# A change to a kernel

A Trainium2 kernel in raw Bass. Each change is traced through the code before it is run; then its result is given, and at the end why.

## The inputs

From the reference program:

~~~python
kernel_name = 'mk_gps_d1_gnn_r8_b77f11'
~~~

The reference program's inputs, by name, type and shape:

~~~text
x: float32 [1250, 768]
src: int32 [41250]
dst: int32 [41250]
L0_gnn_W1: float32 [768, 2048]
L0_gnn_att_src1: float32 [4, 512]
L0_gnn_att_dst1: float32 [4, 512]
L0_gnn_b1: float32 [2048]
L0_gnn_W2: float32 [2048, 768]
L0_gnn_att_src2: float32 [1, 768]
L0_gnn_att_dst2: float32 [1, 768]
L0_gnn_b2: float32 [768]
L0_mix_qkv_w: float32 [2304, 768]
L0_mix_qkv_b: float32 [2304]
L0_mix_proj_w: float32 [768, 768]
L0_mix_proj_b: float32 [768]
L0_mix_rf: float32 [256, 96]
L0_ffn_Wg: float32 [768, 4]
L0_ffn_bg: float32 [4]
L0_ffn_Wge: float32 [4, 768, 8]
L0_ffn_bge: float32 [4, 8]
L0_ffn_W1: float32 [32, 768, 384]
L0_ffn_b1: float32 [32, 384]
L0_ffn_W2: float32 [32, 384, 768]
L0_ffn_b2: float32 [32, 768]
~~~

## The kernel

This version passes the check below. Parts that the changes do not touch are left out, as marked.

~~~python
from contextlib import ExitStack
import concourse.bass as bass
from concourse import mybir
F32 = mybir.dt.float32
F16 = mybir.dt.float16
BF16 = mybir.dt.bfloat16
I32 = mybir.dt.int32
ALU = mybir.AluOpType
ACT = mybir.ActivationFunctionType
AX = mybir.AxisListType
N = 1250
NT = 10
P = N // NT
D = 768
KD = D // 128
# ... lines 16 to 18 left out
KF = F1 // 128
# ... lines 20 to 26 left out
EG = 3
EGP = EROWS // EG
# ... lines 29 to 31 left out
SLO = 314
PADNODE = NW * WIN - 1
BIG = 1.0e30
MH = 8
MD = D // MH
# ... lines 37 to 40 left out
NB = 4
FM = 384
KM = FM // 128
SLOT = 128
MAXT = (4 * N + NE * (SLOT - 1)) // SLOT + NE // 4
AHEAD = 3
MAX_AT = 5
XR = 4
NTAB = MAXT + AHEAD + 1
SLOPE = 0.2
# ... lines 51 to 54 left out
        self.eng, self.sem, self.base, self.i, self.per, self.j = eng, sem, 0, 0, 0, 0
# ... lines 56 to 69 left out
    def sem(self, name):
        self.sems.append(self.nc.alloc_semaphore(name=name))
        return self.sems[-1]
# ... lines 73 to 77 left out
def rows_dma(eng, dst, src, sem):
    eng.dma_start(dst[0:PM], src[0:PM]).then_inc(sem, 16)
    eng.dma_start(dst[PM:P], src[PM:P]).then_inc(sem, 16)
def sb(nc, st, name, shape, dt=F32):
    return st.enter_context(nc.sbuf_tensor(name, shape, dt))
def pb(nc, st, name, shape, dt=F32):
    return st.enter_context(nc.psum_tensor(name, shape, dt))
# ... lines 85 to 93 left out
    x_loaded = [cx.sem(f"norm_x_loaded{t}") for t in range(NT)]
# ... lines 95 to 98 left out
    blank, loaded, iotas, key_ready, turned, span_ready, span_max, copied = (
        cx.sem("edge_" + s) for s in
        ("blank", "loaded", "iotas", "key_ready", "turned", "span_ready", "span_max", "copied"))
# ... lines 102 to 125 left out
        row = sb(nc, st, "edge_row", [EGP, EG])
# ... lines 127 to 134 left out
        block = st.enter_context(nc.Block(no_gpsimd_drain=True))
# ... lines 136 to 142 left out
        def _(sp):
            sp.wait_ge(blank, 2)
            load_edges(sp, di, dst)
            for t in range(0, NT, 2):
                rows_dma(sp, xa[:, t, :], x[t * P:(t + 1) * P, :], x_loaded[t])
            sp.dma_start(rfT[0:MD, :], rf_dram).then_inc(rf_loaded, 16)
            load_next(sp)
# ... lines 150 to 292 left out
def numerator(nc, cx, tag, half, rfT, qT, kv, attn, load_next):
    HH, A, HT = MH // 2, MD + 1, NT // 2
# ... lines 295 to 301 left out
        block = st.enter_context(nc.Block(no_gpsimd_drain=True))
        @block.sync
        def _(sp):
            load_next(sp)
# ... lines 306 to 328 left out
        def _(act):
            act.sem_inc(exped, 6)
            with act.Fori(0, HH // 2) as i:
                for b in range(2):
                    act.wait_ge(num, i * 4 + (2 * b + 2))
                    for j in range(6):
                        m, c = j // CH, j % CH
                        act.wait_ge(feat, i * 12 + (6 * b + j + 1))
                        act.activation(phiq[b][:, m, CHO[c]:CHO[c] + CHW[c]], F[j][:, 0:CHW[c]],
                                       ACT.Exp).then_inc(exped, 1)
# ... lines 339 to 355 left out
    (loaded, turned, copied_a, copied_d, projected, summed, biased) = (
        cx.sem("proj_" + s) for s in ("loaded", "turned", "copied_a", "copied_d", "projected", "summed", "biased"))
    a2_loaded, wa2_step = cx.sem("proj_a2_loaded"), cx.sem("proj_wa2_step")
    stores = [cx.sem(f"proj_stores{b}") for b in range(XR)]
    KC = 4
    w2_loaded = [cx.sem(f"proj_w2_loaded{c}") for c in range(KF // KC)]
# ... lines 362 to 364 left out
        junk = sb(nc, st, "proj_junk", [128, 2, D])
# ... lines 366 to 368 left out
        Y = [[pb(nc, st, f"proj_Y{b}{j}", [P, 384]) for j in range(2)] for b in range(2)]
        block = st.enter_context(nc.Block(no_gpsimd_drain=True))
# ... lines 371 to 390 left out
        def _(pe):
            def turn(t):
                b = t % 2
                if t >= 2:
                    pe.wait_ge(copied_a, t - 1)
                    pe.wait_ge(copied_d, t - 1)
                for k in range(KD):
                    last = pe.transpose(TP[b][k // 3][:, k % 3, :], attn[:, t, k * 128:(k + 1) * 128], ident[0:P, 0:P])
                last.then_inc(turned, 1)
            def project(t):
                b = t % 2
                pe.wait_ge(copied_a, t + 1)
                pe.wait_ge(copied_d, t + 1)
                for j in range(2):
                    if t >= 2:
                        pe.wait_ge(summed, 2 * (t - 2) + (j + 1))
                    for k in range(KD):
                        last = pe.matmul(Y[b][j][:], aT[b][:, k, :], w[:, k, j * 384:(j + 1) * 384],
                                         start=(k == 0), stop=(k == KD - 1))
                    last.then_inc(projected, 1)
            turn(0)
            turn(1)
            pe.wait_ge(w_loaded, 16)
            for t in range(NT):
                project(t)
                if t + 2 < NT:
                    turn(t + 2)
        @block.scalar
        def _(act):
            for t in range(NT):
                act.wait_ge(turned, t + 1)
                if t >= 2:
                    act.wait_ge(projected, 2 * (t - 1))
                act.activation(aT[t % 2][:, 0:3, :], TP[t % 2][0][:], ACT.Copy).then_inc(copied_a, 1)
# ... lines 425 to 465 left out
    HW = D // 2
    for c in range(3):
        cols = slice(c * D + half * HW, c * D + (half + 1) * HW)
        sp.dma_start(w[:, :, c, :], wqkvT[:, cols].rearrange("(k p) n -> p k n", p=128)).then_inc(w_loaded[c], 16)
        sp.dma_start(brow[:, c, :], qkv_b[cols].partition_broadcast(128)).then_inc(b_loaded, 16)
def mix_half_phase(nc, cx, half, rfT, rf_loaded, xnT, ident, w, brow, w_loaded, b_loaded, attn, gnn_w1, a_src, a_dst,
                   wa, keyT, sloT, spans, counting, ct_dram, load_next):
    HH = MH // 2
    HW = HH * MD
    A = MD + 1
# ... lines 476 to 484 left out
    hot, used, counted, s_evac = (cx.sem(tag + "count_" + s) for s in ("hot", "used", "counted", "s_evac"))
# ... lines 486 to 489 left out
    KH = KD // 2
# ... lines 491 to 497 left out
            junk = sb(nc, st1, tag + "junk", [128, 2, C1])
# ... lines 499 to 534 left out
            def _(pool):
                pool.memset(zero[:], 0.0).then_inc(consts, 1)
                pool.memset(vs[:], 1.0).then_inc(consts, 1)
# ... lines 538 to 711 left out
def first_layer_phase(nc, cx, W1, xnT, wa, ident, al, alT_dram, ct_dram, c_dram, mask_dram, mT_dram, h):
    HC, HK, HT = C1 // 2, KD // 2, NT // 2
# ... lines 714 to 716 left out
    J = 2 * H1
# ... lines 718 to 721 left out
    s_ready, t_ready, x_done, x_kept, p2_done, p5_done, p4_done, p3_done, c11, c22, c21, c12 = (
        cx.sem("first_" + s) for s in
        ("s_ready", "t_ready", "x_done", "x_kept", "p2_done", "p5_done", "p4_done", "p3_done", "c11_added", "c22_added",
         "c21_added", "c12_added"))
    rows_loaded, looped, masked, maxed, turned, copied, m_ready, m_turned, m_copied, m_stored, consts = (
        cx.sem("mask_" + s) for s in ("rows_loaded", "looped", "masked", "maxed", "turned", "copied", "m_ready",
                                      "m_turned", "m_copied", "m_stored", "consts"))
    w_loaded = [cx.sem(f"first_w_loaded{b}") for b in range(2)]
# ... lines 730 to 733 left out
    with ExitStack() as st:
        w = [sb(nc, st, f"gnn_w1_{b}", [128, KD, C1]) for b in range(2)]
        S1, S2, S4 = (sb(nc, st, f"first_S{i}", [128, HK, TOK]) for i in (1, 2, 4))
        WT = [[sb(nc, st, f"first_W{b}{i}", [128, HK, HC]) for i in (1, 2, 4)] for b in range(2)]
# ... lines 738 to 740 left out
        junk = sb(nc, st, "mask_junk", [P, N])
        alT, mT = junk[0:J, :], junk[0:H1, :]
        rows = h[:, H1 - 1, :, :].rearrange("p t c -> p (t c)")[:, 0:H1 * N].rearrange("p (h n) -> p h n", n=N)
        large = sb(nc, st, "mask_large", [P, 1])
        big = sb(nc, st, "mask_big", [P, NT, H1])
        m = sb(nc, st, "mask_m", [P, NT, H1])
        X = [pb(nc, st, f"first_X{b}", [P, 512]) for b in range(2)]
        Y2, Y5, Y4 = (pb(nc, st, f"first_Y{i}", [P, 512]) for i in (2, 5, 4))
# ... lines 749 to 751 left out
        B = lambda hd, i, j: w[hd % 2][:, i * HK:(i + 1) * HK, j * HC:(j + 1) * HC]
        S3 = xnT[:, 0:HK, TOK:N]
        C = lambda n, i, j: h[0:P, n // HT, n % HT + i * HT, j * HC:(j + 1) * HC]
        block = st.enter_context(nc.Block(no_gpsimd_drain=True))
        @block.sync
        def _(sp):
            def load_w(hd):
                sp.dma_start(w[hd % 2][:], W1.rearrange("(k p) n -> p k n", p=128)[:, :, hd * C1:(hd + 1) * C1]
                             ).then_inc(w_loaded[hd % 2], 16)
# ... lines 761 to 841 left out
            def tile_of(n, add, done, i, j, bank):
                dve.wait_ge(done, n + 1)
                if (i, j) != (1, 0):
                    dve.wait_ge(x_kept, 3 * n + {(0, 0): 1, (1, 1): 3, (0, 1): 2}[i, j])
                old = C(n, 1, 0) if (i, j) == (1, 1) else C(n, i, j)
                dve.tensor_tensor(C(n, i, j), bank[:, 0:HC], old, ALU.add).then_inc(add, 1)
# ... lines 848 to 882 left out
        def _(act):
            def keep(n, i, j, use):
                act.wait_ge(x_done, 3 * n + use)
                act.activation(C(n, i, j), X[n % 2][:, 0:HC], ACT.Copy).then_inc(x_kept, 1)
# ... lines 887 to 921 left out
        def _(pe):
            def product(bank, stationary, moving, fresh, done):
                for k in range(HK):
                    last = pe.matmul(bank[:, 0:HC], stationary(k), moving[:, k, :], start=fresh and k == 0,
                                     stop=k == HK - 1, skip_group_check=True)
                last.then_inc(done, 1)
            def first(n):
                hd, t = n // HT, n % HT
                if t == 0:
                    pe.wait_ge(w_loaded[hd % 2], 16 * (hd // 2 + 1))
                if n >= 2:
                    pe.wait_ge(x_kept, 3 * (n - 1))
                product(X[n % 2], lambda k: xnT[:, k, t * P:(t + 1) * P], B(hd, 0, 0), True, x_done)
            def second(n):
                hd, t = n // HT, n % HT
                if n >= 1:
                    pe.wait_ge(c11, n)
                product(Y2, lambda k: xnT[:, HK + k, t * P:(t + 1) * P], B(hd, 1, 0), True, p2_done)
            def sixth(n):
                hd, t = n // HT, n % HT
                if n == 0:
                    pe.wait_ge(s_ready, 2)
                pe.wait_ge(t_ready, 4 * hd + 2)
                pe.wait_ge(x_kept, 3 * n + 1)
                product(X[n % 2], lambda k: S2[:, k, t * P:(t + 1) * P], WT[hd % 2][1], False, x_done)
            def fifth(n):
                hd, t = n // HT, n % HT
                if n >= 1:
                    pe.wait_ge(c12, n)
                product(Y5, lambda k: S1[:, k, t * P:(t + 1) * P], WT[hd % 2][0], True, p5_done)
            def seventh(n):
                hd, t = n // HT, n % HT
                if n == 0:
                    pe.wait_ge(s_ready, 3)
                pe.wait_ge(t_ready, 4 * hd + 3)
                pe.wait_ge(x_kept, 3 * n + 2)
                product(X[n % 2], lambda k: S3[:, k, t * P:(t + 1) * P], B(hd, 0, 1), False, x_done)
            def fourth(n):
                hd, t = n // HT, n % HT
                pe.wait_ge(t_ready, 4 * hd + 4)
                if n >= 1:
                    pe.wait_ge(c21, n)
                product(Y4, lambda k: xnT[:, HK + k, (HT + t) * P:(HT + t + 1) * P], WT[hd % 2][2], True, p4_done)
            def third(n):
                hd, t = n // HT, n % HT
                if n == 0:
                    pe.wait_ge(s_ready, 4)
                pe.wait_ge(c22, n + 1)
                product(Y5, lambda k: S4[:, k, t * P:(t + 1) * P], B(hd, 1, 1), False, p3_done)
            def turn(t):
# ... lines 972 to 976 left out
                for j in range(3):
# ... lines 978 to 980 left out
                    last.then_inc(turned, 1)
# ... lines 982 to 992 left out
            for n in range(PAIRS):
# ... lines 994 to 1004 left out
                third(n)
                if n == MAX_PAIR:
                    pe.wait_ge(copied, NT)
                    pe.wait_ge(m_ready, 1)
                    for j in range(3):
# ... lines 1010 to 1016 stand in the diff
         "b_loaded"))
    rows_loaded = [cx.sem(f"gat1_rows_loaded{b}") for b in range(2)]
    c_loaded = [cx.sem(f"gat1_c_loaded{b}") for b in range(2)]
    stored = [cx.sem(f"gat1_stored{b}") for b in range(2)]
    HC = C1 // 2
    HT16 = 16 * NT // 2
    with ExitStack() as st:
# ... lines 1024 to 1027 left out
        wt = [sb(nc, st, f"gat1_wt{b}", [P, NT, P]) for b in range(2)]
        cnt = [sb(nc, st, f"gat1_cnt{b}", [P, NT, P]) for b in range(2)]
        rden = [sb(nc, st, f"gat1_rden{b}", [P, 1]) for b in range(2)]
# ... lines 1031 to 1033 left out
        Z = [[pb(nc, st, f"gat1_Z{b}{j}", [P, HC + j]) for j in range(2)] for b in range(2)]
        T = [pb(nc, st, f"gat1_T{b}", [128, 4, P]) for b in range(2)]
        block = st.enter_context(nc.Block(no_gpsimd_drain=True))
# ... lines 1037 to 1043 left out
        def _(sp):
            sp.dma_start(brow[:], b1.partition_broadcast(128)).then_inc(b_loaded, 16)
            def load_rows(hd, b):
                sp.dma_start(rows[b][:, 0, :], alT_dram[bass.ds(hd + H1, 1), :].partition_broadcast(128)
                             ).then_inc(rows_loaded[b], 16)
                sp.dma_start(rows[b][:, 1, :], mT_dram[bass.ds(hd, 1), :].partition_broadcast(128)
                             ).then_inc(rows_loaded[b], 16)
            load_rows(0, 0)
            def body(hd, b, first, last):
                if not last:
                    if not first:
                        sp.wait_ge(e_ready, hd * NT)
                    load_rows(hd + 1, 1 - b)
# ... lines 1057 to 1063 stand in the diff
                made = [0]
                def step(ins):
                    made[0] += 1
                    ins.then_inc(dve_step, 1)
                    dve.wait_ge(dve_step, before + made[0])
# ... lines 1069 to 1073 left out
            def scores(hd, t, hb):
                b, g = t % 2, hd * NT + t
                step = steps(2 * g if isinstance(g, int) and g < 2 else g * STEPS - 6)
                if t == 0:
                    dve.wait_ge(rows_loaded[hb], (hd - hb) * 16 + 32)
# ... lines 1079 to 1084 left out
                dve.tensor_tensor(e[b][:], u[:], rows[hb][0:P, 1:2, t * P:(t + 1) * P].to_broadcast([P, NT, P]),
                                  ALU.subtract).then_inc(e_ready, 1)
            def weights(hd, t):
# ... lines 1088 to 1091 left out
                dve.tensor_tensor(wt[b][:], e[b][:], cnt[b][:], ALU.mult).then_inc(w_ready, 1)
# ... lines 1093 to 1127 left out
        def _(act):
# ... lines 1129 to 1151 left out
            for b in range(2):
                act.wait_ge(stored[b], H1 * HT16)
        @block.tensor
        def _(pe):
            pe.sem_inc(agg, 2)
            pe.sem_inc(turned, 2)
# ... lines 1158 to 1167 left out
            def turn(hd, t):
# ... lines 1169 to 1173 left out
                last.then_inc(turned, 1)
            aggregate(0, 0)
            def body(hd, hb, first, last):
                for t in range(NT):
                    if t + 1 < NT:
                        aggregate(hd, t + 1)
                    elif not last:
# ... lines 1181 to 1318 stand in the diff
    def put(self, ins):
        self.n += 1
        ins.then_inc(self.sem, 1)
        return self.n
    def after(self, n):
        self.eng.wait_ge(self.sem, n)
def gat2_route_phase(nc, cx, al2, m2T_dram, c_dram, h2, x1, x_loaded, rows_t, rows_loaded, wg, wge, bg, bge, xn2_dram,
                     out, ident, b2s, b2_loaded, b2_dram, comb, cT, codes, posm, etab, offs, total, ntile, tstart,
                     load_experts, out_stored):
    BATCHES = ((0, 4), (4, 7), (7, 10))
    EARLY = 5
# ... lines 1330 to 1336 stand in the diff
        ("m_loaded", "e_ready", "exp_done", "w_ready", "agg", "summed", "dve_step"))
    c_loaded = [cx.sem(f"gat2_c_loaded{b}") for b in range(2)]
    (stats_done, sqrt_done, scale_ready, xn_ready, turned, t_evac, w_loaded, lg_done, lg_added, zeroed, zstored) = (
        cx.sem("rn_" + s) for s in
        ("stats_done", "sqrt_done", "scale_ready", "xn_ready", "turned", "t_evac", "w_loaded", "lg_done", "lg_added",
# ... lines 1342 to 1348 left out
    with ExitStack() as st:
# ... lines 1350 to 1352 left out
        wt = [sb(nc, st, f"gat2_wt{b}", [P, NT, P]) for b in range(2)]
        cnt = [sb(nc, st, f"gat2_cnt{b}", [P, NT, P]) for b in range(2)]
        rden = [sb(nc, st, f"gat2_rden{b}", [P, 1]) for b in range(2)]
# ... lines 1356 to 1393 left out
        Z = [[pb(nc, st, f"gat2_Z{b}{j}", [P, CW[j]]) for j in range(2)] for b in range(2)]
# ... lines 1395 to 1400 left out
        block = st.enter_context(nc.Block(no_gpsimd_drain=True))
# ... lines 1402 to 1468 left out
        def _(dve):
            steps = Steps(dve, dve_step)
            def step(ins):
                steps.after(steps.put(ins))
            def scores(t):
# ... lines 1474 to 1483 left out
                dve.tensor_tensor(e[b][:], u[:], rows_m[0:P, t * P:(t + 1) * P].unsqueeze(1).to_broadcast([P, NT, P]),
                                  ALU.subtract).then_inc(e_ready, 1)
            def weights(t):
# ... lines 1487 to 1490 left out
                    dve.wait_ge(agg, t - 1)
                dve.tensor_tensor(wt[b][:], e[b][:], cnt[b][:], ALU.mult).then_inc(w_ready, 1)
# ... lines 1493 to 1502 stand in the diff
                    last = dve.bn_stats(stats[:, t, g, :], x1[:, t, g * 384:(g + 1) * 384])
                step(last)
                step(dve.bn_aggr(mv[:, t, :], stats[:, t, :, :]))
                dve.tensor_scalar(veps[:, t:t + 1], mv[:, t, 1:2], EPS, None, ALU.add).then_inc(stats_done, 1)
            def scale(t):
# ... lines 1508 to 1512 left out
            def logits(t):
                if t == 0:
                    dve.wait_ge(w_loaded, 64)
# ... lines 1516 to 1533 left out
            def select(k):
# ... lines 1535 to 1562 left out
                for t in range(lo, hi):
                    ins = dve.tensor_tensor(cum[:, t + 1, :], cum[:, t, :],
# ... lines 1565 to 1723 left out
        def _(pe):
            uses, given = [0], [0]
            def aggregate(t, j):
                b = t % 2
                if j == 0:
                    pe.wait_ge(w_ready, t + 1)
# ... lines 1730 to 1736 stand in the diff
            def turn(t):
                pe.wait_ge(xn_ready, t + 1)
# ... lines 1739 to 1743 left out
                last.then_inc(turned, 1)
            def logits(t):
                pe.wait_ge(t_evac, use_of(t) + 1)
                if t == 0:
                    pe.wait_ge(w_loaded, 64)
# ... lines 1749 to 1755 left out
            def turn_gates(k):
# ... lines 1757 to 1760 left out
                pe.transpose(T[0][0:NE * (hi - lo), 0, :], comb[:, lo * NG:hi * NG, :].rearrange("p a e -> p (a e)"),
                             ident[0:P, 0:P]).then_inc(turned, 1)
# ... lines 1763 to 1822 left out
def load_expert(eng, W1, W2, weights, w_loaded, e, b):
    w1, w2 = weights
    eng.dma_start(w1[b], W1[e, :, :, :].rearrange("o p k n -> p (o k) n")).then_inc(w_loaded[b], 16)
    eng.dma_start(w2[b], W2[e, :, :, :].rearrange("o p k n -> p (o k) n")).then_inc(w_loaded[b], 16)
def expert_phase(nc, cx, W1, W2, weights, early, b1T, w_loaded, b1_loaded, xn2_dram, out, out_stored, x1, comb, cT, b2s,
# ... lines 1828 to 1838 left out
    w1, w2 = weights
    SLOTS = 4
    with ExitStack() as st:
# ... lines 1842 to 1850 left out
        X = sb(nc, st, "ex_X", [SLOT, D])
        xT = sb(nc, st, "ex_xT", [128, KD, SLOT])
        hT = sb(nc, st, "ex_hT", [128, KM, SLOT])
# ... lines 1854 to 1859 left out
        block = st.enter_context(nc.Block(no_gpsimd_drain=True))
# ... lines 1861 to 1869 left out
        def _(sp):
# ... lines 1871 to 1876 left out
            with sp.Fori(1, NE // NB) as i:
                for b in range(NB):
                    done = sp.value_load(tstart[0:1, bass.ds(i * NB + (b + 1 - NB), 1)], min_val=1, max_val=MAXT)
# ... lines 1880 to 1942 left out
            def second(n):
                slot = slot_of(dve, n)
                dve.wait_ge(added, n * 16)
                dve.tensor_scalar(idS[:], ids[:, slot], 1.0, None, ALU.mult).then_inc(idS_ready, 1)
                dve.wait_ge(gemm2, n + 1)
                dve.tensor_scalar(y[:, 0:384], PY[0][:], gate[:, slot], None, ALU.mult).then_inc(y_d, 1)
# ... lines 1949 to 1967 left out
        def _(act):
# ... lines 1969 to 1971 left out
            def first(n):
                e = expert_of(act, n)
                act.wait_ge(gemm2, n)
                for m in range(KM):
                    act.wait_ge(gemm1, n * KM + (m + 1))
                    act.activation(hT[:, m, :], PH[m][:], ACT.Gelu, bias=b1T[:, bass.ds(act.snap(e * KM + m), 1)]
                                   ).then_inc(h_gelu, 1)
            def second(n):
                slot = slot_of(act, n)
                act.wait_ge(idx_ready, n + 1)
                act.wait_ge(added, n * 16)
                act.wait_ge(gemm2, n + 1)
                act.activation(y[:, 384:768], PY[1][:], ACT.Copy, scale=gate[:, slot]).then_inc(y_a, 1)
# ... lines 1985 to 1998 left out
        def _(pe):
# ... lines 2000 to 2018 left out
            def first(n, b):
                pe.wait_ge(xT_d, n + 1)
                pe.wait_ge(xT_a, n + 1)
                for m in range(KM):
                    pe.wait_ge(h_gelu, n * KM + (m + 1))
                    for k in range(KD):
                        last = pe.matmul(PH[m][:], w1[b][:, k, m * 128:(m + 1) * 128], xT[:, k, :],
                                         start=(k == 0), stop=(k == KD - 1))
                    last.then_inc(gemm1, 1)
            def second(n, b):
                pe.wait_ge(y_d, n)
                pe.wait_ge(y_a, n + 1)
                pe.wait_ge(h_gelu, n * KM + 2 * KM)
                for j in range(2):
                    for k in range(KM):
                        last = pe.matmul(PY[j][:], hT[:, k, :], w2[b][:, k, j * 384:(j + 1) * 384],
                                         start=(k == 0), stop=(k == KM - 1))
                last.then_inc(gemm2, 1)
# ... lines 2037 to 2078 left out
def build(nc, ins, out):
    x = ins["x"]
    dram = lambda name, *shape: nc.dram_tensor(name, shape, F32).ap()
    with ExitStack() as st:
        cx = Ctx(nc)
        x1_dram = dram("x1_dram", N, D)
        alT_dram = dram("alT_dram", 2 * H1, N)
        mT_dram = dram("mT_dram", H1, N)
        al2T_dram = dram("al2T_dram", 2, N)
        m2T_dram = dram("m2T_dram", 1, N)
        ct_dram = dram("ct_dram", NW * 128, SLO)
# ... lines 2090 to 2099 stand in the diff
                sloT = sb(nc, st2, "sloT", [128, EROWS])
                spans = sb(nc, st2, "spans", [1, 2 * NW], I32)
                attn = sb(nc, st2, "attn", [P, NT, D])
                w_qkv = sb(nc, st2, "mix_w", [128, KD, 3, D // 2])
                b_qkv = sb(nc, st2, "mix_brow", [128, 3, D // 2])
# ... lines 2105 to 2127 left out
                proj_phase(nc, cx, attn, w_proj, proj_loaded, ins["L0_mix_proj_b"], ins["L0_gnn_b2"], x, xr,
                           xr_loaded, x1_dram, ident, ins["L0_gnn_W2"], ins["L0_gnn_att_src2"], ins["L0_gnn_att_dst2"], wa2)
            cx.clear()
            al = sb(nc, st1, "al", [P, NT, 2 * H1])
            h = sb(nc, st1, "h", [128, H1, NT, C1 + 1])
# ... lines 2133 to 2140 stand in the diff
        etab = sb(nc, st, "etab", [1, NTAB], I32)
        offs = sb(nc, st, "offs", [P, NTAB])
        total = sb(nc, st, "total", [1, 1], I32)
        ntile = sb(nc, st, "ntile", [1, NE], I32)
        tstart = sb(nc, st, "tstart", [1, NE], I32)
        comb = sb(nc, st, "comb", [P, NT * NG, EPG])
# ... lines 2147 to 2153 stand in the diff
        ex_w1 = [shared[:, b * (W1C + W2C):b * (W1C + W2C) + W1C].rearrange("p (k n) -> p k n", n=FM)
                 for b in range(EARLY)]
        ex_w2 = [shared[:, b * (W1C + W2C) + W1C:(b + 1) * (W1C + W2C)].rearrange("p (k n) -> p k n", n=D)
                 for b in range(EARLY)]
        def load_experts(eng):
            eng.dma_start(b1T[:], ins["L0_ffn_b1"]).then_inc(b1_loaded, 16)
            for b in range(EARLY):
# ... lines 2161 to 2173 stand in the diff
                             load_experts, out_stored)
        for b in range(EARLY, NB):
            ex_w1.append(sb(nc, st, f"ex_w1_{b}", [128, KD, FM])[:])
            ex_w2.append(sb(nc, st, f"ex_w2_{b}", [128, KM, D])[:])
        expert_phase(nc, cx, ins["L0_ffn_W1"], ins["L0_ffn_W2"], (ex_w1, ex_w2), EARLY, b1T, ex_loaded, b1_loaded,
                     xn2_dram, out, out_stored, x1, comb, cT, b2s, ident, codes, posm, etab, offs, total, ntile,
                     tstart)
def kernel(**inputs):
# ... lines 2182 to 2185 left out
    ins = {k: nc.dram_tensor(f"in_{k}", a.shape, mybir.dt.from_np(a.dtype), kind="ExternalInput").ap()
# ... lines 2187 to 2191 left out
~~~

## The check

Each version is built for the chip and then run in the instruction-level simulator with its race detector on. The run must end, and the outputs must be finite and agree with the reference within bounds. A version can fail by a data race, a semaphore race, a deadlock, NaN or inf, wrong values, a read of memory that it has not written, or a refusal by the build. The simulator fills memory that was never written with NaN and refuses most reads of bytes that still belong to an earlier tile.

## Change 1, to the kernel above

~~~diff
--- before.py
+++ after.py
@@ -1010,7 +1010,7 @@
                         for t in range(width[j]):
                             last = pe.transpose(T[j][0:H1, t * P:(t + 1) * P], m[:, 4 * j + t, :], ident[0:P, 0:P])
                         last.then_inc(m_turned, 1)
-def gat1_phase(nc, cx, b1, h, al, alT_dram, mT_dram, c_dram, h1T_dram, ident):
+def gat1_phase(nc, cx, b1, h, al, alT_dram, mT_dram, c_dram, h1T_dram, ident, W2, wa2, w2, w2_loaded, ext_ready):
     (e_ready, exp_done, w_ready, agg, mn_ready, exp_mn, elu_ready, turned, t_evac, dve_step, b_loaded) = (
         cx.sem("gat1_" + s) for s in
         ("e_ready", "exp_done", "w_ready", "agg", "mn_ready", "exp_mn", "elu_ready", "turned", "t_evac", "dve_step",
@@ -1057,7 +1057,13 @@
                 for t in range(NT):
                     sp.wait_ge(w_ready, hd * NT + (t + 1))
                     rows_dma(sp, cnt[t % 2], c_dram[t, :, :].rearrange("p (t d) -> p t d", d=P), c_loaded[t % 2])
+                    if first and t % 2 == 1 and t // 2 < KF // 4:
+                        load_second_weights(sp, t // 2, W2, w2, w2_loaded)
             heads(sp, body)
+        @block.gpsimd
+        def _(pool):
+            pool.memset(w2[:, :, D + 2:D + 4], 0.0).then_inc(ext_ready, 1)
+            pool.tensor_copy(w2[:, :, D // 2:D // 2 + 2], wa2[:]).then_inc(ext_ready, 1)
         @block.vector
         def _(dve):
             def steps(before):
@@ -1181,138 +1187,253 @@
                         aggregate(hd + 1, 0)
                     turn(hd, t)
             heads(pe, body)
-def gat2_project_phase(nc, cx, W2, wa2, w, h1T_dram, mask_dram, ident, h2, al2, al2T_dram, m2T_dram, x1_dram, x1,
-                       x_loaded, rows_t, rows_loaded):
-    KC = 4
-    HW = D // 2
+def load_second_weights(eng, c, W2, w, w_loaded):
+    KC, HW = 4, D // 2
+    for j in range(2):
+        eng.dma_start(w[:, c * KC:(c + 1) * KC, j * (HW + 2):j * (HW + 2) + HW],
+                      W2[c * KC * 128:(c + 1) * KC * 128, j * HW:(j + 1) * HW].rearrange("(k p) n -> p k n", p=128)
+                      ).then_inc(w_loaded, 16)
+def gat2_project_phase(nc, cx, w, w_loaded, ext_ready, h1T_dram, s_dram, mask_dram, ident, h2, al2T_dram, m2T_dram,
+                       x1_dram, x1_all, x1, x_loaded, rows_t, rows_loaded):
+    KH, HT, HW = KF // 2, NT // 2, D // 2
     W = HW + 2
-    projected, ev_first, ev_second, ext_ready, turned, copied, stored = (
+    PART = KH * P
+    in_loaded = [cx.sem(f"gat2p_in{b}") for b in range(2)]
+    s_loaded = [cx.sem(f"gat2p_s{k}") for k in range(4)]
+    s1_ready, s2_ready, s3_ready, s4_ready, s1_kept, s4_kept, t_ready, sum_step = (
         cx.sem("gat2p_" + s) for s in
-        ("projected", "ev_first", "ev_second", "ext_ready", "turned", "copied", "stored"))
+        ("s1_ready", "s2_ready", "s3_ready", "s4_ready", "s1_kept", "s4_kept", "t_ready", "sum_step"))
+    x_done, x_kept, p2_done, p4_done, p5_done, p3_done, c11, c21, c22, c12 = (
+        cx.sem("gat2p_" + s) for s in
+        ("x_done", "x_kept", "p2_done", "p4_done", "p5_done", "p3_done", "c11_added", "c21_added", "c22_added",
+         "c12_added"))
+    turned, copied, stored = (cx.sem("gat2p_" + s) for s in ("turned", "copied", "stored"))
     row_loaded, mask_loaded, maxed, m_ready, m_turned, m_copied, m_stored = (
         cx.sem("gat2m_" + s) for s in
         ("row_loaded", "mask_loaded", "maxed", "m_ready", "m_turned", "m_copied", "m_stored"))
     dve_step = cx.sem("gat2m_step")
-    w_loaded = [[cx.sem(f"gat2p_w{j}{c}") for c in range(KF // KC)] for j in range(2)]
-    in_loaded = [cx.sem(f"gat2p_in{b}") for b in range(2)]
     with ExitStack() as st:
         junk = sb(nc, st, "gat2p_junk", [P, N])
-        hT = [sb(nc, st, f"gat2p_hT{b}", [128, KF, P]) for b in range(2)]
-        alT = sb(nc, st, "gat2p_alT", [2, N])
+        alT, mT = junk[0:2, :], junk[0:1, :]
+        pair = [sb(nc, st, f"gat2p_hT{b}", [128, 2, KF * P]) for b in range(2)]
+        T1 = sb(nc, st, "gat2p_T1", [128, KH, W])
+        flat = x1_all[:].rearrange("p t d -> p (t d)")
+        T2, T4 = (flat[:, i * KH * W:(i + 1) * KH * W].rearrange("p (k n) -> p k n", n=W) for i in range(2))
+        S = flat[:, 2 * KH * W:2 * KH * W + PART]
         mask = sb(nc, st, "gat2p_mask", [P, NT, N], BF16)
         row = sb(nc, st, "gat2p_row", [128, N])
         big = sb(nc, st, "gat2p_big", [P, NT])
         m = sb(nc, st, "gat2p_m", [P, NT])
-        mT = sb(nc, st, "gat2p_mT", [1, N])
-        Y = [[pb(nc, st, f"gat2p_Y{b}{j}", [P, W]) for j in range(2)] for b in range(2)]
+        X = [pb(nc, st, f"gat2p_X{b}", [P, 512]) for b in range(2)]
+        Y2, Y4 = (pb(nc, st, f"gat2p_Y{i}", [P, 512]) for i in (2, 4))
         T = [pb(nc, st, f"gat2p_T{j}", [2, 4, P]) for j in range(3)]
         width = [4, 4, 2]
+        B = lambda i, j: w[:, i * KH:(i + 1) * KH, j * W:(j + 1) * W]
+        A = lambda n, i, j: pair[n % 2][:, i, j * PART:(j + 1) * PART]
+        kept = lambda n: pair[1 - n % 4 // 2][:, n % 2, :]
+        C = lambda n, i, j: h2[:, 2 * n + i, j * W:(j + 1) * W]
+        al2 = h2[:, :, HW:W]
         block = st.enter_context(nc.Block(no_gpsimd_drain=True))
         @block.sync
         def _(sp):
-            def load_h(q):
-                sp.dma_start(hT[q % 2][:], h1T_dram[q % NT, :, :].rearrange("p (f d) -> p f d", d=P)
-                             ).then_inc(in_loaded[q % 2], 16)
-            def load_w(j, c):
-                cols = slice(j * W, j * W + HW)
-                sp.dma_start(w[:, c * KC:(c + 1) * KC, cols],
-                             W2[c * KC * 128:(c + 1) * KC * 128, j * HW:(j + 1) * HW]
-                             .rearrange("(k p) n -> p k n", p=128)).then_inc(w_loaded[j][c], 16)
-            load_h(0)
-            for c in range(KF // KC):
-                load_w(0, c)
-            load_h(1)
-            for q in range(2, 2 * NT):
-                sp.wait_ge(projected, q - 1)
-                load_h(q)
-                if q - 2 < KF // KC:
-                    load_w(1, q - 2)
-                if q - 2 < NT:
-                    rows_dma(sp, mask[:, q - 2, :], mask_dram[q - 2, :, :], mask_loaded)
-                if q >= NT:
-                    rows_dma(sp, x1[:, q - NT, :], x1_dram[(q - NT) * P:(q - NT + 1) * P, :], x_loaded)
+            def load_pair(n):
+                for i in range(2):
+                    sp.dma_start(pair[n % 2][:, i, :], h1T_dram[2 * n + i, :, :]).then_inc(in_loaded[n % 2], 16)
+            def load_mask(t):
+                rows_dma(sp, mask[:, t, :], mask_dram[t, :, :], mask_loaded)
+            def load_sums(n):
+                sp.wait_ge(s1_kept, 16 * (n + 1))
+                sp.wait_ge(s4_kept, 16 * (n + 1))
+                sp.dma_start(kept(n), s_dram[n, :, :]).then_inc(s_loaded[n % 4], 16)
+            load_pair(0)
+            load_pair(1)
+            for n in range(2, HT):
+                sp.wait_ge(x_done, 3 * (n - 1))
+                sp.wait_ge(s4_kept, 16 * (n - 1))
+                load_pair(n)
+                for t in range(4 * (n - 2), min(4 * (n - 1), NT)):
+                    load_mask(t)
+            sp.wait_ge(x_done, 3 * (HT - 1))
+            sp.wait_ge(s4_kept, 16 * (HT - 1))
+            load_sums(0)
+            load_sums(1)
+            sp.wait_ge(x_done, 3 * HT)
+            sp.wait_ge(s4_kept, 16 * HT)
+            load_sums(2)
+            load_sums(3)
+            for t in range(4):
+                rows_dma(sp, x1[:, t, :], x1_dram[t * P:(t + 1) * P, :], x_loaded)
+            sp.wait_ge(p3_done, 1)
+            load_sums(4)
+            for t in range(4, NT):
+                rows_dma(sp, x1[:, t, :], x1_dram[t * P:(t + 1) * P, :], x_loaded)
         @block.gpsimd
         def _(pool):
-            pool.tensor_copy(w[:, :, HW:W], wa2[:]).then_inc(ext_ready, 1)
+            for n in range(HT):
+                pool.wait_ge(s1_ready, n + 1)
+                pool.dma_start(s_dram[n, :, 0:PART], S).then_inc(s1_kept, 16)
+                pool.wait_ge(s4_ready, n + 1)
+                pool.dma_start(s_dram[n, :, PART:2 * PART], A(n, 0, 1)).then_inc(s4_kept, 16)
         @block.vector
         def _(dve):
             step = Chain(dve, dve_step)
-            dve.memset(h2[:, :, D:D + 1], 1.0)
-            for t in range(NT):
-                dve.wait_ge(projected, t + 1)
-                dve.tensor_copy(h2[:, t, 0:HW], Y[t % 2][0][:, 0:HW]).then_inc(ev_first, 1)
-                dve.tensor_copy(al2[:, t, :], Y[t % 2][0][:, HW:W]).then_inc(ev_first, 1)
+            def row_sums(n):
+                dve.wait_ge(in_loaded[n % 2], 32 * (n // 2 + 1))
+                if n >= 1:
+                    dve.wait_ge(x_done, 3 * n - 1)
+                dve.tensor_tensor(S, A(n, 1, 0), A(n, 1, 1), ALU.add).then_inc(s1_ready, 1)
+                dve.wait_ge(s1_ready, n + 1)
+                dve.tensor_tensor(A(n, 1, 0), A(n, 0, 0), A(n, 1, 0), ALU.subtract).then_inc(s3_ready, 1)
+            def row_sums_kept(n):
+                dve.wait_ge(s1_kept, 16 * (n + 1))
+                dve.tensor_tensor(S, S, A(n, 0, 0), ALU.subtract).then_inc(s2_ready, 1)
+            def last_sum(n):
+                dve.wait_ge(s2_ready, n + 1)
+                dve.wait_ge(p2_done, n + 1)
+                dve.tensor_tensor(A(n, 0, 1), A(n, 0, 1), S, ALU.subtract).then_inc(s4_ready, 1)
+            def tile_of(n, add, done, i, j, bank, old, kept_before):
+                dve.wait_ge(done, n + 1)
+                if kept_before:
+                    dve.wait_ge(x_kept, 3 * n + kept_before)
+                dve.tensor_tensor(C(n, i, j), bank[:, 0:W], old, ALU.add).then_inc(add, 1)
+            def largest(t):
+                if t >= 1:
+                    dve.wait_ge(maxed, t)
+                dve.tensor_tensor_reduce(out=junk[:], in0=row[0:P, :], in1=mask[:, t, :], scale=1.0, scalar=-3.0e38,
+                                         op0=ALU.subtract, op1=ALU.max, accum_out=big[:, t:t + 1]).then_inc(maxed, 1)
+            dve.wait_ge(ext_ready, 2)
+            dve.wait_ge(w_loaded, 128)
+            dve.tensor_tensor(T1[:], B(0, 1), B(0, 0), ALU.subtract).then_inc(t_ready, 1)
+            row_sums(0)
+            dve.wait_ge(t_ready, 1)
+            dve.tensor_tensor(T2, B(1, 1), T1[:], ALU.subtract).then_inc(t_ready, 1)
+            row_sums_kept(0)
+            dve.tensor_tensor(B(0, 1), B(1, 1), B(0, 1), ALU.subtract).then_inc(t_ready, 1)
+            dve.wait_ge(t_ready, 2)
+            dve.tensor_tensor(T4, B(1, 0), T2, ALU.subtract).then_inc(t_ready, 1)
+            for n in range(HT):
+                tile_of(n, c11, p2_done, 0, 0, Y2, C(n, 0, 0), 1)
+                last_sum(n)
+                if n + 1 < HT:
+                    row_sums(n + 1)
+                    row_sums_kept(n + 1)
+                tile_of(n, c21, p4_done, 1, 0, Y4, C(n, 1, 1), 3)
+            tile_of(0, c22, p5_done, 1, 1, X[0], C(0, 1, 1), 0)
             for j in range(3):
                 dve.wait_ge(turned, j + 1)
                 dve.tensor_copy(alT[:, 4 * j * P:(4 * j + width[j]) * P],
                                 T[j][:, 0:width[j], :].rearrange("p t d -> p (t d)")).then_inc(copied, 1)
+            tile_of(1, c22, p5_done, 1, 1, X[1], C(1, 1, 1), 0)
+            tile_of(0, c12, p3_done, 0, 1, X[0], C(0, 0, 1), 0)
             dve.wait_ge(row_loaded, 16)
             dve.wait_ge(mask_loaded, 32 * NT)
-            for t in range(NT):
-                if t >= 1:
-                    dve.wait_ge(maxed, t)
-                dve.tensor_tensor_reduce(out=junk[:], in0=row[0:P, :], in1=mask[:, t, :], scale=1.0, scalar=-3.0e38,
-                                         op0=ALU.subtract, op1=ALU.max, accum_out=big[:, t:t + 1]).then_inc(maxed, 1)
-            dve.wait_ge(maxed, NT)
-            dve.wait_ge(ev_first, 2 * NT)
-            step(dve.tensor_tensor(big[:], big[:], al2[:, :, 1], ALU.add))
-            dve.scalar_tensor_tensor(m[:], big[:], SLOPE, big[:], ALU.mult, ALU.max).then_inc(m_ready, 1)
+            largest(0)
+            for n in range(1, HT - 1):
+                tile_of(n + 1, c22, p5_done, 1, 1, X[(n + 1) % 2], C(n + 1, 1, 1), 0)
+                for t in range(3 * n - 2, 3 * n + 1):
+                    largest(t)
+                if n == HT - 2:
+                    dve.wait_ge(maxed, NT)
+                    dve.wait_ge(c21, HT)
+                    step(dve.tensor_tensor(big[:], big[:], al2[:, :, 1], ALU.add))
+                    dve.scalar_tensor_tensor(m[:], big[:], SLOPE, big[:], ALU.mult, ALU.max).then_inc(m_ready, 1)
+                tile_of(n, c12, p3_done, 0, 1, X[n % 2], C(n, 0, 1), 0)
             for j in range(3):
                 dve.wait_ge(m_turned, j + 1)
                 dve.tensor_copy(mT[:, 4 * j * P:(4 * j + width[j]) * P],
                                 T[j][0:1, 0:width[j], :].rearrange("p t d -> p (t d)")).then_inc(m_copied, 1)
+            tile_of(HT - 1, c12, p3_done, 0, 1, X[0], C(HT - 1, 0, 1), 0)
+            dve.wait_ge(c12, HT)
+            dve.wait_ge(c22, HT)
+            dve.memset(h2[:, :, 2 * W - 2:2 * W - 1], 1.0)
         @block.scalar
         def _(act):
-            def evacuate(t):
-                act.wait_ge(projected, NT + t + 1)
-                act.activation(h2[:, t, HW:D], Y[t % 2][1][:, 0:HW], ACT.Copy).then_inc(ev_second, 1)
-            evacuate(0)
+            def keep(n, use, i, j):
+                act.wait_ge(x_done, 3 * n + use)
+                act.activation(C(n, i, j), X[n % 2][:, 0:W], ACT.Copy).then_inc(x_kept, 1)
+            for n in range(HT):
+                keep(n, 1, 0, 0)
+                keep(n, 2, 0, 1)
+                keep(n, 3, 1, 1)
             act.wait_ge(copied, 3)
-            act.dma_start(al2T_dram, alT[:]).then_inc(stored, 16)
+            act.dma_start(al2T_dram, alT).then_inc(stored, 16)
             act.wait_ge(stored, 16)
             act.dma_start(row[:], al2T_dram[0, :].partition_broadcast(128)).then_inc(row_loaded, 16)
             act.dma_start(rows_t[:], al2T_dram[1, :].partition_broadcast(128)).then_inc(rows_loaded, 16)
-            for t in range(1, MAX_AT + 1):
-                evacuate(t)
             act.wait_ge(m_copied, 3)
-            act.dma_start(m2T_dram, mT[:]).then_inc(m_stored, 16)
-            for t in range(MAX_AT + 1, NT):
-                evacuate(t)
+            act.dma_start(m2T_dram, mT).then_inc(m_stored, 16)
             act.wait_ge(m_stored, 16)
         @block.tensor
         def _(pe):
-            def project(q):
-                t, j = q % NT, q // NT
-                b = t % 2
-                pe.wait_ge(in_loaded[q % 2], q // 2 * 16 + 16)
-                if t >= 2:
-                    pe.wait_ge(ev_second if j else ev_first, t - 1 if j else 2 * (t - 1))
-                cols = slice(j * W, j * W + HW) if j else slice(0, W)
-                for c in range(KF // KC):
-                    if t == 0:
-                        pe.wait_ge(w_loaded[j][c], 16)
-                    for k in range(c * KC, (c + 1) * KC):
-                        last = pe.matmul(Y[b][j][:, 0:HW if j else W], hT[q % 2][:, k, :], w[:, k, cols],
-                                         start=(k == 0), stop=(k == KF - 1))
-                last.then_inc(projected, 1)
-            pe.wait_ge(ext_ready, 1)
-            for q in range(NT + 1):
-                project(q)
-            pe.wait_ge(ev_first, 2 * NT)
+            def product(bank, stationary, moving, fresh, done):
+                for k in range(KH):
+                    last = pe.matmul(bank[:, 0:W], stationary[:, k * P:(k + 1) * P], moving[:, k, :],
+                                     start=fresh and k == 0, stop=k == KH - 1, skip_group_check=True)
+                last.then_inc(done, 1)
+            def first(n):
+                pe.wait_ge(in_loaded[n % 2], 32 * (n // 2 + 1))
+                if n >= 2:
+                    pe.wait_ge(x_kept, 3 * (n - 1))
+                product(X[n % 2], A(n, 0, 0), B(0, 0), True, x_done)
+            def second(n):
+                if n >= 1:
+                    pe.wait_ge(c11, n)
+                product(Y2, A(n, 0, 1), B(1, 0), True, p2_done)
+            def sixth(n):
+                if n == 0:
+                    pe.wait_ge(t_ready, 2)
+                pe.wait_ge(s2_ready, n + 1)
+                pe.wait_ge(x_kept, 3 * n + 1)
+                product(X[n % 2], S, T2, False, x_done)
+            def seventh(n):
+                if n == 0:
+                    pe.wait_ge(t_ready, 3)
+                pe.wait_ge(s3_ready, n + 1)
+                pe.wait_ge(x_kept, 3 * n + 2)
+                product(X[n % 2], A(n, 1, 0), B(0, 1), False, x_done)
+            def fourth(n):
+                if n == 0:
+                    pe.wait_ge(t_ready, 4)
+                else:
+                    pe.wait_ge(c21, n)
+                product(Y4, A(n, 1, 1), T4, True, p4_done)
+            def fifth(n):
+                pe.wait_ge(s_loaded[n % 4], 16 * (n // 4 + 1))
+                if n < 2:
+                    pe.wait_ge(x_kept, 3 * (HT - n))
+                else:
+                    pe.wait_ge(c12, n - 1)
+                product(X[n % 2], kept(n)[:, 0:PART], T1, True, p5_done)
+            def third(n):
+                pe.wait_ge(c22, n + 1)
+                product(X[n % 2], kept(n)[:, PART:2 * PART], B(1, 1), False, p3_done)
+            pe.wait_ge(ext_ready, 2)
+            pe.wait_ge(w_loaded, 128)
+            for n in range(HT):
+                first(n)
+                second(n)
+                sixth(n)
+                fourth(n)
+                seventh(n)
+            fifth(0)
+            pe.wait_ge(c21, HT)
+            pe.wait_ge(c11, HT)
             for j in range(3):
                 for t in range(width[j]):
                     last = pe.transpose(T[j][:, t, :], al2[:, 4 * j + t, :], ident[0:P, 0:P])
                 last.then_inc(turned, 1)
-            for q in range(NT + 1, NT + MAX_AT + 1):
-                project(q)
+            fifth(1)
+            for n in range(HT - 1):
+                third(n)
+                if n + 2 < HT:
+                    fifth(n + 2)
             pe.wait_ge(copied, 3)
             pe.wait_ge(m_ready, 1)
             for j in range(3):
                 for t in range(width[j]):
                     last = pe.transpose(T[j][0:1, t, :], m[:, 4 * j + t:4 * j + t + 1], ident[0:P, 0:P])
                 last.then_inc(m_turned, 1)
-            for q in range(NT + MAX_AT + 1, 2 * NT):
-                project(q)
+            third(HT - 1)
 class Steps:
     def __init__(self, eng, sem):
         self.eng, self.sem, self.n = eng, sem, 0
@@ -1330,7 +1451,7 @@
     UNITS = [((0, 1), 0), ((0, 1), 1), ((2, 3), 0), ((2, 3), 1), ((4, 5), 0), ((4, 5), 1), ((6,), 0), ((6,), 1)]
     L = NG + NE
     TG = NT * NG
-    CW = [385, 384]
+    CW = [384, 385]
     CONSTS = 10
     (m_loaded, e_ready, exp_done, w_ready, agg, summed, dve_step) = (
         cx.sem("gat2_" + s) for s in
@@ -1493,10 +1614,10 @@
             def add(t):
                 b = t % 2
                 dve.wait_ge(agg, t + 1)
-                step(dve.tensor_scalar(rden[b][:], Z[b][1][:, 383:384], 1e-16, None, ALU.add))
+                step(dve.tensor_scalar(rden[b][:], Z[b][1][:, 384:385], 1e-16, None, ALU.add))
                 step(dve.reciprocal(rden[b][:], rden[b][:]))
-                dve.scalar_tensor_tensor(x1[:, t, 0:385], Z[b][0][:], rden[b][:], x1[:, t, 0:385], ALU.mult, ALU.add)
-                dve.scalar_tensor_tensor(x1[:, t, 385:D], Z[b][1][:, 0:383], rden[b][:], x1[:, t, 385:D],
+                dve.scalar_tensor_tensor(x1[:, t, 0:384], Z[b][0][:], rden[b][:], x1[:, t, 0:384], ALU.mult, ALU.add)
+                dve.scalar_tensor_tensor(x1[:, t, 384:D], Z[b][1][:, 0:384], rden[b][:], x1[:, t, 384:D],
                                          ALU.mult, ALU.add).then_inc(summed, 1)
                 dve.wait_ge(summed, t + 1)
                 for g in range(2):
@@ -1730,7 +1851,7 @@
                     if t >= 2:
                         pe.wait_ge(summed, t - 1)
                 for s in range(NT):
-                    last = pe.matmul(Z[b][j][:], wt[b][:, s, :], h2[:, s, 385 * j:385 * j + CW[j]],
+                    last = pe.matmul(Z[b][j][:], wt[b][:, s, :], h2[:, s, 386 * j:386 * j + CW[j]],
                                      start=(s == 0), stop=(s == NT - 1))
                 if j == 1:
                     last.then_inc(agg, 1)
@@ -2090,10 +2211,12 @@
         c_dram = dram("c_dram", NT, P, N)
         mask_dram = nc.dram_tensor("mask_dram", (NT, P, N), BF16).ap()
         h1T_dram = dram("h1T_dram", NT, 128, KF * P)
+        s_dram = dram("s_dram", NT // 2, 128, KF * P)
         ident = sb(nc, st, "ident", [128, 128])
         wa2 = sb(nc, st, "gnn_wa2", [128, KF, 2])
         with ExitStack() as st1:
-            xnT = sb(nc, st1, "xnT", [128, KD, N])
+            st_x = ExitStack()
+            xnT = st_x.enter_context(nc.sbuf_tensor("xnT", [128, KD, N], F32, side="right"))
             wa = sb(nc, st1, "gnn_wa", [128, KD, 2 * H1])
             with ExitStack() as st2:
                 keyT = sb(nc, st2, "keyT", [128, EROWS])
@@ -2133,8 +2256,14 @@
             first_layer_phase(nc, cx, ins["L0_gnn_W1"], xnT, wa, ident, al, alT_dram, ct_dram, c_dram, mask_dram,
                               mT_dram, h)
             cx.clear()
-            gat1_phase(nc, cx, ins["L0_gnn_b1"], h, al, alT_dram, mT_dram, c_dram, h1T_dram, ident)
-        x1 = sb(nc, st, "x1", [P, NT, D])
+            st_x.close()
+            shared = st.enter_context(nc.sbuf_tensor("w2_and_experts", [128, KF * (D + 4)], F32, side="right"))
+            w2 = shared[:].rearrange("p (k n) -> p k n", n=D + 4)
+            w2_loaded, ext_ready = cx.sem("gat2p_w_loaded"), cx.sem("gat2p_ext_ready")
+            gat1_phase(nc, cx, ins["L0_gnn_b1"], h, al, alT_dram, mT_dram, c_dram, h1T_dram, ident, ins["L0_gnn_W2"],
+                       wa2, w2, w2_loaded, ext_ready)
+        x1_all = sb(nc, st, "x1", [128, NT, D])
+        x1 = x1_all[0:P]
         x1_loaded = cx.sem("x1_loaded")
         codes = sb(nc, st, "codes", [P, NT, NE, 6], BF16)
         posm = sb(nc, st, "posm", [P, NT, NE])
@@ -2147,7 +2276,6 @@
         cT = sb(nc, st, "cT", [4 * NE, 3, P])
         b2s = sb(nc, st, "b2", [4 * NE, D])
         b1T = sb(nc, st, "ex_b1T", [128, NE * KM])
-        shared = sb(nc, st, "w2_and_experts", [128, KF * (D + 2)])
         W1C, W2C, EARLY = KD * FM, KM * D, 2
         ex_loaded = [cx.sem(f"ex_w_loaded{b}") for b in range(NB)]
         b1_loaded, b2_loaded, out_stored = cx.sem("ex_b1_loaded"), cx.sem("b2_loaded"), cx.sem("out_stored")
@@ -2161,13 +2289,12 @@
                 load_expert(eng, ins["L0_ffn_W1"], ins["L0_ffn_W2"], (ex_w1, ex_w2), ex_loaded, slice(b, b + 1), b)
         xn2_dram = dram("xn2_dram", N + SLOT, D)
         with ExitStack() as st1:
-            h2 = sb(nc, st1, "h2", [P, NT, D + 1])
-            al2 = sb(nc, st1, "al2", [P, NT, 2])
+            h2 = sb(nc, st1, "h2", [P, NT, D + 4])
+            al2 = h2[:, :, D // 2:D // 2 + 2]
             rows_t = sb(nc, st1, "gat2_rows_t", [128, N])
             rows_loaded = cx.sem("gat2_rows_loaded")
-            gat2_project_phase(nc, cx, ins["L0_gnn_W2"], wa2, shared[:].rearrange("p (k n) -> p k n", n=D + 2), h1T_dram,
-                               mask_dram, ident, h2, al2, al2T_dram, m2T_dram, x1_dram, x1, x1_loaded, rows_t,
-                               rows_loaded)
+            gat2_project_phase(nc, cx, w2, w2_loaded, ext_ready, h1T_dram, s_dram, mask_dram, ident, h2, al2T_dram,
+                               m2T_dram, x1_dram, x1_all, x1, x1_loaded, rows_t, rows_loaded)
             gat2_route_phase(nc, cx, al2, m2T_dram, c_dram, h2, x1, x1_loaded, rows_t, rows_loaded, ins["L0_ffn_Wg"],
                              ins["L0_ffn_Wge"], ins["L0_ffn_bg"], ins["L0_ffn_bge"], xn2_dram, out, ident, b2s,
                              b2_loaded, ins["L0_ffn_b2"], comb, cT, codes, posm, etab, offs, total, ntile, tstart,
~~~

### Trace

1. Hunks, in order.
   - gat1 signature gains W2, wa2, w2 and two semaphores.
   - SP in gat1 loads W2 chunks at odd `t`, and a Pool block writes `w2` columns 770:772 and 384:386.
   - `gat2_project_phase` becomes a Winograd seven-product scheme: `pair`, `T1`, T2/T4/S inside `x1_all`, `s_dram`, PSUM X0, X1, Y2, Y4, T0..T2.
   - `CW` becomes [384, 385]. `add` and `aggregate` use column 384 and stride 386.
   - `build`: `s_dram` is added, `xnT` goes on the right side and closes early, `shared` is widened and placed right, `x1_all` gets 128 partitions, `al2` is a view of `h2`.

2. Sizes. gat1's T tile holds four 128-blocks per head, so C1 = 512. `rows` needs H1*1250 ≤ 10*513, which fits H1 = 4. Then KF = 16, KH = 8, W = 386, PART = 1000, HT = 5. W2 chunks go out at t = 1, 3, 5, 7 of the first head: 8 DMAs, 128 counts, matching `wait_ge(w_loaded, 128)`. The flat views need 2*3088 + 1000 = 7176 of 7680 elements. PSUM uses 2+2+3 = 7 banks, and 386 fp32 fit in a bank.

3. Are all `w2` columns written before T1 reads them? DMAs cover 0:384 and 386:770, Pool covers 384:386 and 770:772. `ext_ready` 2 and `w_loaded` 128 are awaited by DVE and PE. No `cx.clear()` stands between gat1 and the project phase in the printed lines, so the counts survive.

4. Algebra. S1=A21+A22, S3=A11-A21, S2=S1-A11, S4=A12-S2; T1=B12-B11, T2=B22-T1, T3=B22-B12, T4=B21-T2. Keeps give P1, P1+P6, P1+P6+P7. C11 adds P2 and C21 adds A22*T4, whose sign is already turned. C22 adds P5. C12 adds P5+P3 to keep 2. All are correct. Columns 384 and 385 of C11/C21 give al2, and column 770 becomes the ones column after `c12`, `c22` reach 5. `aggregate` j=1 reads 386:771, so the denominator is at index 384, as `add` reads.

5. In-place operands. T3 overwrites B(0,1) after `t_ready` 1, when T1 has read it. PE reads it only after 3. A(n,1,0) is overwritten after `s1_ready`. A(n,0,1) is overwritten after `p2_done` n+1. S is rewritten for n+1 after `x_done` 3n+2, sixth(n), and after DVE's own last_sum(n) read, which precedes it in the strict FIFO with the pipeline drain. Pool's store of S is closed by `s1_kept`.

6. First loop, n = 0: first, second, sixth (s2_ready 1, x_kept 1), fourth (t_ready 4), seventh (s3_ready 1, x_kept 2). DVE: c11, last_sum(0), row_sums(1) on x_done 2, then `s1_kept` 32. Pool reaches that store after s4_ready 1 and s1_ready 2, so nothing cycles. n = 2: pair 0 reloads on x_done 3 and s4_kept 16; PE waits in_loaded 64. n = 4 waits x_done 9, s4_kept 48, in_loaded 96.

7. Can `s4_kept` be met by mixed increments? Pool issues S4 store n without waiting for store n-1. Store 1 needs s4_ready 2, hence row_sums_kept(1), hence `s1_kept` 32. That S1 store 1 was issued by Pool after S4 store 0. The Trainium skill's DMA page says a semaphore increment is a strongly ordered write that lands only after every earlier write from that SDMA engine, across queues. A full S1 count on all 16 engines therefore puts S4 store 0 behind it, if both stores spread over the same engines. 128 partitions give k = 16. So store 0's data has landed before store 1 is issued. The same chain holds for stores 3 and 4 at the wait for 64. A detector that ignores this queue order could still object; this stays the weak point.

8. Second loop. kept(0), kept(1) fill pair[1] after x_done 12 and s4_kept 64 (n = 3 finished). kept(2), kept(3) fill pair[0] after 15 and 80. kept(4) replaces kept(0) after p3_done 1. `s_loaded[0]` reaches 32 for n = 4. fifth(0) waits x_kept 15, fifth(1) 12, fifth(2..4) c12 1..3, so each X bank is evacuated first. third(n) waits c22 n+1, so DVE's read of P5 precedes accumulation.

9. DVE order against PE: c22(0), three alT copies, c22(1), c12(0), largest(0), c22(2), largest 1..3, c12(1), c22(3), 4..6, c12(2), c22(4), 7..9, m, c12(3), mT copies, c12(4). PE: fifth0, turns, fifth1, third0, fifth2, third1, fifth3, third2, fifth4, third3, m turns, third4. Each wait is met by an earlier item on the other list. Masks arrive as 4+4+2 tiles, 320 counts.

10. `junk` sharing: alT is stored before `row_loaded`, which precedes largest(0). mT is written after `maxed` 10. T banks are reused after `copied` 3.

11. x1 overwriting scratch: tiles 0..3 end at element 3072, inside T2 (0:3088), after x_done 15. Tiles 4..9 cover T4 and S after p3_done 1, by which time fourth(4), sixth(4) and last_sum(4) are finished.

12. Space. The project phase holds about 30720 + 49408 + 30880 + 5000*3 + 32000 + 12352 + 25000 bytes, near 195 KB, plus roughly 13 KB of small tables, under about 212,800. In gat1, `w2` costs 19408 more than `xnT` did. Printed and inferred buffers reach about 208 KB, but several declarations are left out, so the total cannot be formed. `xnT` leaves the right side before `shared` enters it, after the preceding block has ended.

13. Weighing. Algebra, layout, counts and bank hand-offs close. The riskiest access is pair reuse under `s4_kept`, closed by the interposed `s1_kept` wait and strongly ordered increments. Next comes gat1's space. A pass is the forecast, with a semaphore race as the main alternative.

Verdict before the run: it passes the check (chance of passing: 66 in 100).

### Result

The version was refused by the build.

~~~text
ValueError: Tensor name 'gat2p_T1' already used (TensorDebugInfo(tensor_name='gat2p_T1', format='NHC', shape=VecI64([128, 8, 386])))
  line 2316, in kernel: build(nc, ins, out)
  line 2296, in build: gat2_project_phase(nc, cx, w2, w2_loaded, ext_ready, h1T_dram, s_dram, mask_dram, ident, h2, al2T_dram,
  line 1229, in gat2_project_phase: T = [pb(nc, st, f"gat2p_T{j}", [2, 4, P]) for j in range(3)]
  line 84, in pb: return st.enter_context(nc.psum_tensor(name, shape, dt))
~~~

## Trying a fix

The build refuses the name `gat2p_T1`, already held by a tensor of shape [128, 8, 386]. That shape is `[128, KH, W]` with KH = 8 and W = 384 + 2, so the holder is the new SBUF tensor `T1 = sb(nc, st, "gat2p_T1", ...)`. The traceback's line 1229 is the PSUM list `T`, named `f"gat2p_T{j}"`: j = 0 succeeds and j = 1 asks for the same string. The list was there before the change; the added `T1` line set the fault off. SBUF and PSUM tensors therefore share one set of names. A repair must give one of the two a free name. Renaming the SBUF tensor touches one line and leaves the older list alone. The other printed tensor names of the phase, `X`, `Y2`, `Y4`, `pair`, `junk`, `mask`, `row`, `big` and `m`, show no second clash.

~~~diff
--- before.py
+++ after.py
@@ -1217,5 +1217,5 @@
         alT, mT = junk[0:2, :], junk[0:1, :]
         pair = [sb(nc, st, f"gat2p_hT{b}", [128, 2, KF * P]) for b in range(2)]
-        T1 = sb(nc, st, "gat2p_T1", [128, KH, W])
+        T1 = sb(nc, st, "gat2p_WT1", [128, KH, W])
         flat = x1_all[:].rearrange("p t d -> p (t d)")
         T2, T4 = (flat[:, i * KH * W:(i + 1) * KH * W].rearrange("p (k n) -> p k n", n=W) for i in range(2))
~~~

The name `gat2p_WT1` is used nowhere else in the printed lines, and the rename moves no byte, count or instruction. The refusal came after gat1 and all SBUF tensors of the project phase had been declared, which speaks for their space; PSUM needs seven banks. What the fault may have hidden is a race at `s4_kept`, or a space total in the route phase, which grows by under 200 bytes per partition. Chance of passing: 77 in 100.

The patched version failed with a data race.

~~~text
RaceCondition: Single-core race (core 0)
WRITE(x1) without proper synchronization with prior op READ(x1) which is DVE instruction #1694, but this WRITE is only synchronized with DVE instructions through #1690.
Prior Instruction I-15898 : DVE TensorTensor wait:S[gat2p_p2_done]>=1 out=[dt.float32@gat2p_hT0_set+1000:[[4000, 128], [1, 1000]]] in=[dt.float32@gat2p_hT0_set+1000:[[4000, 128], [1, 1000]], dt.float32@x1_set+6176:[[7680, 128], [1, 1000]]] op=AluOpType.subtract  update:S[gat2p_s4_ready]++1
Current Instruction I-15901 : DVE TensorTensor wait:S[gat2p_x_done]>=2 out=[dt.float32@x1_set+6176:[[7680, 128], [1, 1000]]] in=[dt.float32@gat2p_hT1_set+2000:[[4000, 128], [1, 1000]], dt.float32@gat2p_hT1_set+3000:[[4000, 128], [1, 1000]]] op=AluOpType.add  update:S[gat2p_s1_ready]++1
~~~

### A second try, on top of the first

The first fault is gone: the names clear the build, and a race that it hid now shows. I-15898 is `last_sum(0)`, which waits `p2_done` 1 and reads S, the part of x1 at element 6176 = 2*8*386. I-15901 is the first operation of `row_sums(1)`, which overwrites S after `x_done` 2. That count comes from `sixth(0)`, which waited `s2_ready` 1 and so covers DVE only up to an earlier operation. Step 5 relied on DVE's own order, but the check wants a semaphore. The repair must wait for `s4_ready` n before S is rewritten. DVE's other reuses recount as covered. The stores may have a like gap: step 7's ordering of `s4_kept` rests on writes within a queue, which are unordered, so store n might count towards an earlier wait. Pool is to wait for `s4_kept` 16n as well.

~~~diff
--- before.py
+++ after.py
@@ -1274,4 +1274,6 @@
                 pool.dma_start(s_dram[n, :, 0:PART], S).then_inc(s1_kept, 16)
                 pool.wait_ge(s4_ready, n + 1)
+                if n >= 1:
+                    pool.wait_ge(s4_kept, 16 * n)
                 pool.dma_start(s_dram[n, :, PART:2 * PART], A(n, 0, 1)).then_inc(s4_kept, 16)
         @block.vector
@@ -1282,4 +1284,5 @@
                 if n >= 1:
                     dve.wait_ge(x_done, 3 * n - 1)
+                    dve.wait_ge(s4_ready, n)
                 dve.tensor_tensor(S, A(n, 1, 0), A(n, 1, 1), ALU.add).then_inc(s1_ready, 1)
                 dve.wait_ge(s1_ready, n + 1)
~~~

`row_sums(n)` follows `last_sum(n - 1)` on DVE, which raises `s4_ready` to n, so the new wait is always met and orders the read before the write. Pool's wait depends only on its own earlier store, so it closes no cycle, and each store's increments now follow those already counted. What remains is the second loop, with x1 loaded over T2, T4 and S, and the route phase with its shifted columns; both recount cleanly where printed. Chance of passing: 79 in 100.

The patched version passed the check.

The last run confirms both faults gone for the check; the patched version was not run on a chip. The `s4_ready` wait cures the reported race. Pool's `s4_kept` wait is more than the message asks. "rests on writes within a queue" is false: step 7 rests on strongly ordered increments and on the awaited `s1_kept` count. The seven-product scheme stays whole.

## Why change 1 failed

The rule that decides the build comes from the message: a tensor name must be unique even between an SBUF and a PSUM tensor. Before the change the PSUM list had the same names, but no SBUF tensor shared one, so nothing clashed.

The second fault has a rule of its own, shown by the race report. A DVE operation that overwrites a buffer needs a semaphore path or an explicit drain between it and the last DVE operation that reads it, even though both run on one engine. DVE's order alone does not satisfy the check. The buffer `S` and its reuse came with the change, so no earlier line had to protect it.

On a chip. The build refuses this version, so no program exists and nothing reaches a chip.

The trace in hindsight. No step visited the name strings. Step 1 listed `T1` and "T0..T2" in one sentence, step 2 counted the PSUM banks and step 12 the bytes. Expanding the f-string for j = 0, 1, 2 would have shown the clash in the printed diff.

Step 5 is weak as well, as the second run showed. It let DVE's FIFO and "the pipeline drain" order the read of `S` in `last_sum(n)` before the write in `row_sums(n + 1)`. The Trainium skill's VectorE page calls the DRAIN a start-to-start gap, not a data-visibility fence. Its measurements there concern a read after a write, so the page does not settle this write after a read on a chip; for the check, the race report does.

Step 7 worried about mixed `s4_kept` increments. No report named them, and the patched version adds a wait there.

To carry over. When a change adds a named tensor to a phase, expand every f-string name in that phase, SBUF and PSUM together, and look for a repeat there and among the names of the tensors allocated around it. When it reuses scratch within one engine, look for a semaphore path or an explicit drain between the last read and the next write.
